# A change to a kernel

A Trainium2 kernel in raw Bass. Each change is traced through the code before it is run; then its result is given, and at the end why.

## The inputs

From the reference program:

~~~python
kernel_name = 'mk_xattn_ffn_d1_seqx_r4_665f51'
~~~

The reference program's inputs, by name, type and shape:

~~~text
x: float32 [16, 256, 256]
ctx_1024: float32 [16, 256, 256]
L0_xattn_Wq: float32 [256, 256]
L0_xattn_bq: float32 [256]
L0_xattn_Wk: float32 [256, 256]
L0_xattn_bk: float32 [256]
L0_xattn_Wv: float32 [256, 256]
L0_xattn_bv: float32 [256]
L0_ffn_Wg: float32 [256, 8]
L0_ffn_W1: float32 [8, 256, 1024]
L0_ffn_b1: float32 [8, 1024]
L0_ffn_W2: float32 [8, 1024, 256]
L0_ffn_b2: float32 [8, 256]
~~~

## The kernel

This version passes the check below. Parts that the changes do not touch are left out, as marked.

~~~python
import math
from contextlib import ExitStack
import numpy as np
import concourse.bass as bass
from concourse import mybir
F32 = mybir.dt.float32
F16 = mybir.dt.float16
BF16 = mybir.dt.bfloat16
I32 = mybir.dt.int32
ALU = mybir.AluOpType
ACT = mybir.ActivationFunctionType
AX = mybir.AxisListType
P = 128
def build(nc, x_d, ctx_d, wq_d, bq_d, wk_d, bk_d, wv_d, bv_d, wg_d, w1_d, b1_d, w2_d, b2_d, out_d):
    B, S, D = x_d.shape
    E, _, FF = w1_d.shape
    N = B * S
    K = max(N * 2 // E, 1)
    NT = N // P
    TP = 4
    NP = NT // TP
    PT_ = TP * P
    DC = D // P
    FC = FF // P
    KT = K // P
    SC = S // P
    EPS = 1e-5
    XS = 4.0
    AS = 16.0
    QS = XS * AS
    PS = 4096.0
    FS = 256.0
    SCORE = 1.0 / (QS * QS * math.sqrt(D))
    BITS = 30
    ROUNDS = BITS // 2
    UNROLL = 3
    HOTS = 4
    KEEP = 5
    SPLIT = 2
    NOWHERE = float(N)
    with ExitStack() as stack:
        def sb(name, shape, dt=F32):
            return stack.enter_context(nc.sbuf_tensor(name, shape, dt))
        def sem(name):
            return stack.enter_context(nc.semaphore(name))
        rows_d = nc.dram_tensor("rows_d", [N, D + E], F32).ap()
# ... lines 47 to 64 left out
        wg = sb("wg", [P, DC, E])
# ... lines 66 to 71 left out
        xres = sb("xres", [P, NT, D])
        ctx = sb("ctx", [P, TP, D])
        xn = sb("xn", [P, TP, D])
        xn2 = sb("xn2", [P, TP, D])
        st1 = sb("st1", [P, TP, 6]); mv1 = sb("mv1", [P, TP, 2])
        rstd1 = sb("rstd1", [P, TP]); nmr1 = sb("nmr1", [P, TP])
        st2 = sb("st2", [P, TP, 6]); mv2 = sb("mv2", [P, TP, 2])
        rstd2 = sb("rstd2", [P, TP]); nmr2 = sb("nmr2", [P, TP])
        xT = [sb(f"xT{i}", [P, DC, PT_], F16) for i in "hl"]
        cT = [sb(f"cT{i}", [P, DC, PT_], F16) for i in "hl"]
        qT = [sb(f"qT{i}", [P, DC, PT_], F16) for i in "hl"]
        kT = [sb(f"kT{i}", [P, DC, PT_], F16) for i in "hl"]
        v = [sb(f"v{i}", [P, TP, D], F16) for i in "hl"]
        prob = sb("prob", [P, TP, S])
        pT = [sb(f"pT{i}", [P, SC, PT_], F16) for i in "hl"]
        nmax = sb("nmax", [P, TP]); nbias = sb("nbias", [P, TP])
        rsum = sb("rsum", [P, TP]); rinv = sb("rinv", [P, TP]); rinvs = sb("rinvs", [P, TP])
        xn2T = sb("xn2T", [P, DC, PT_])
        logit = sb("logit", [P, NT, E])
        gate = sb("gate", [P, NT, E])
        HT = NT // 2
# ... lines 93 to 118 left out
        b1e = sb("b1e", [P, FC])
        b2e = sb("b2e", [P, D])
        g32 = sb("g32", [P, 2, PT_])
        hid = [xres[:, i * NT // 2:(i + 1) * NT // 2, :].bitcast(F16).rearrange("p t d -> p (t d)")
               .rearrange("p (f k) -> p f k", f=FC) for i in range(2)]
        yt = sb("yt", [P, 2, D])
        yo = sb("yo", [P, KT, D])
        bank = [stack.enter_context(nc.psum_tensor(f"bank{i}", [P, 2, 512], F32)) for i in range(4)]
        A_, B_, C_, D_ = bank
        names = """ld_x0 ld_x1 ld_w ld_wg ld_b ld_bv ld_b2 ld_ctx const0 const1 const2 and_s same_s
            w_hi_s w_lo_s b_tr b_col b_qk
            ln1_st ln1_mv ln1_eps ln1_rstd ln1_mr ln1_nmr xn_rdy xbv
            x_tr x_hi x_lo c_tr c_hi c_lo q_mm q_hi q_lo k_mm k_hi k_lo v_mm v_hi v_lo
            s_mm s_max s_nb s_exp s_ri s_ris p_tr p_hi p_lo o_mm o_ev
            ln2_st ln2_mv ln2_eps ln2_rstd ln2_mr ln2_nmr xn2_rdy st_x1 st_xn
            x2_tr x2_ev l_mm l_ev
            gate_r st_gate key_tr key_ev init_s srch_tr srch_cmp srch_mm srch_sel srch_base srch_step
            kq_s kq_mm above_s tot_s pref_mm pos_a pos_s split_i early_s
            lo_s hot_s hie_s hi_s val_s id_mm id_ev ids_s_ idss_s gat_a gat_b ge_s ex_tr ex_hi ex_lo
# ... lines 138 to 142 left out
        def phase_a(engine, body):
            for n in range(MID0):
                body(n, n)
            with engine.Fori(MID0, MID1 + 1) as n:
                body(n, None)
            for n in range(MID1 + 1, NP + 2):
                body(n, n)
        def runs(n, k, shift):
            return k is None or 0 <= k - shift < NP
        def tiles(n):
            return bass.ds(n * TP, TP)
        @block.sync
        def _(sp):
            xv = x_d.rearrange("b (c p) d -> p (b c) d", p=P)
            cv = ctx_d.rearrange("b (c p) d -> p (b c) d", p=P)
            ov = out_d.rearrange("b (c p) d -> p (b c) d", p=P)
            rv = rows_d.rearrange("(t p) d -> p t d", p=P)
            sp.dma_start(xres[:, 0:TP, :], xv[:, 0:TP, :]).then_inc(s["ld_x0"], 16)
            sp.dma_start(ctx[:, :, :], cv[:, 0:TP, :]).then_inc(s["ld_ctx"], 16)
            for i, w_d in enumerate((wq_d, wk_d, wv_d)):
                sp.dma_start(w_raw[:, i], w_d.rearrange("(c p) e -> p c e", p=P)).then_inc(s["ld_w"], 16)
            sp.dma_start(brow[0:NB1, :], b1_d.rearrange("e (f p) -> (e f) p", p=P)).then_inc(s["ld_b"], 16)
            sp.dma_start(brow[NB1:NB1 + DC, :], bq_d.rearrange("(f p) -> f p", p=P)).then_inc(s["ld_b"], 16)
            sp.dma_start(brow[NB1 + DC:NB1 + 2 * DC, :], bk_d.rearrange("(f p) -> f p", p=P)).then_inc(s["ld_b"], 16)
            sp.dma_start(xres[:, TP:NT, :], xv[:, TP:NT, :]).then_inc(s["ld_x1"], 16)
            sp.dma_start(wg[:, :, :], wg_d.rearrange("(c p) e -> p c e", p=P)).then_inc(s["ld_wg"], 16)
            for t in range(TP):
                sp.dma_start(bv_bc[:, t, :], bv_d.partition_broadcast(P)).then_inc(s["ld_bv"], 16)
            for e in range(E):
                sp.dma_start(b2_bc[:, e, :], b2_d[e, :].partition_broadcast(P)).then_inc(s["ld_b2"], 16)
            sp.dma_start(w1r[:, :, :], w1_d[0].rearrange("(c p) f -> p c f", p=P)).then_inc(s["ld_w1"], 16)
            sp.dma_start(w2r[:, :, :], w2_d[0].rearrange("(c p) f -> p c f", p=P)).then_inc(s["ld_w2"], 16)
            def body(n, k):
                if runs(n, k, -1):
                    sp.wait_ge(s["c_tr"], n + 1)
                    sp.dma_start(ctx[:, :, :], cv[:, tiles(n + 1), :]).then_inc(s["ld_ctx"], 16)
                if runs(n, k, 2):
                    sp.wait_ge(s["xn2_rdy"], TP * (n - 1))
                    sp.dma_start(rv[:, tiles(n - 2), 0:D], xn2[:, :, :]).then_inc(s["st_xn"], 16)
                if runs(n, k, 1):
                    sp.wait_ge(s["o_ev"], TP * n)
                    sp.dma_start(ov[:, tiles(n - 1), :], xres[:, tiles(n - 1), :]).then_inc(s["st_x1"], 16)
            phase_a(sp, body)
            sp.wait_ge(s["gate_r"], 1)
# ... lines 187 to 192 left out
            sp.wait_ge(s["sc_done"], 16 * KT * E)
            sp.wait_ge(s["st_x1"], 16 * NP)
            sp.wait_ge(s["st_xn"], 16 * NP)
            sp.wait_ge(s["st_gate"], 16)
        @block.gpsimd
        def _(pool):
            pool.memset(ident[:], 0.0).then_inc(s["const0"], 1)
            pool.memset(before16[:], 1.0).then_inc(s["const0"], 1)
            pool.memset(pick[:], 0.0).then_inc(s["const0"], 1)
            pool.wait_ge(s["const0"], 3)
            pool.affine_select(out=ident[:], in_=ident[:], compare_op=ALU.not_equal, fill=1.0, base=0,
                               pattern=[[-1, P]], channel_multiplier=1).then_inc(s["const1"], 1)
            pool.affine_select(out=before16[:], in_=before16[:], compare_op=ALU.is_gt, fill=0.0, base=0,
                               pattern=[[1, P]], channel_multiplier=-1).then_inc(s["const1"], 1)
            pool.affine_select(out=pick[:], in_=pick[:], compare_op=ALU.not_equal, fill=1.0, base=0,
                               pattern=[[-1, E]], channel_multiplier=1).then_inc(s["const1"], 1)
            pool.memset(mhalf[:], -0.5).then_inc(s["const1"], 1)
            pool.memset(eps[:], EPS).then_inc(s["const1"], 1)
            pool.memset(minus[:], -1.0).then_inc(s["const1"], 1)
            pool.memset(ones16[:], 1.0).then_inc(s["const1"], 1)
            pool.memset(onesf[:], 1.0).then_inc(s["const1"], 1)
            def ln_scale(mv, rstd, nmr, a, n):
                pool.tensor_tensor(rstd[:], mv[:, :, 1], eps[:], ALU.add).then_inc(s[a + "_eps"], 1)
                pool.wait_ge(s[a + "_eps"], n + 1)
                pool.tensor_tensor(rstd[:], rstd[:], mhalf[:], ALU.pow).then_inc(s[a + "_rstd"], 1)
                pool.wait_ge(s[a + "_rstd"], n + 1)
                pool.tensor_tensor(nmr[:], mv[:, :, 0], rstd[:], ALU.mult).then_inc(s[a + "_mr"], 1)
                pool.wait_ge(s[a + "_mr"], n + 1)
                pool.tensor_tensor(nmr[:], nmr[:], minus[:], ALU.mult).then_inc(s[a + "_nmr"], 1)
            def ln1(n, first=False):
                pool.wait_ge(s["ln1_mv"], TP * (n + 1))
                if not first:
                    pool.wait_ge(s["xn_rdy"], TP * n)
                ln_scale(mv1, rstd1, nmr1, "ln1", n)
            def add_bv(n):
                pool.wait_ge(s["xn_rdy"], TP * (n + 1))
                pool.tensor_tensor(xres[:, tiles(n), :], xres[:, tiles(n), :], bv_bc[:], ALU.add).then_inc(s["xbv"], 1)
# ... lines 230 to 233 left out
            def body(n, k):
                if runs(n, k, -1):
                    ln1(n + 1)
                    add_bv(n + 1)
                if runs(n, k, 1):
                    pool.wait_ge(s["ln2_mv"], TP * n)
                    if k != 1:
                        pool.wait_ge(s["xn2_rdy"], TP * (n - 1))
                    ln_scale(mv2, rstd2, nmr2, "ln2", n - 1)
                if k == 1:
                    pool.iota(apart[:], [[1, P]], base=P, channel_multiplier=-1).then_inc(s["const2"], 1)
                    pool.iota(iota16[:], [[1, P], [0, NT]], base=0, channel_multiplier=0, allow_small_or_imprecise_dtypes=True).then_inc(s["const2"], 1)
                    pool.iota(iota8[:], [[0, NT], [1, KT]], base=0, channel_multiplier=0, allow_small_or_imprecise_dtypes=True).then_inc(s["const2"], 1)
                    pool.iota(tileno[:], [[1, NT], [0, KT]], base=0, channel_multiplier=0, allow_small_or_imprecise_dtypes=True).then_inc(s["const2"], 1)
                    pool.iota(partno[:], [[0, 1]], base=0, channel_multiplier=1, allow_small_or_imprecise_dtypes=True).then_inc(s["const2"], 1)
            phase_a(pool, body)
            rows_out = out_d.rearrange("b s d -> (b s) d")
            def gather(e, first):
                pool.wait_ge(s["ids_s_"], e + 1)
                if not first:
                    pool.wait_ge(s["ex_tr"], 4 * e)
                    pool.wait_ge(s["ge_s"], e)
                    pool.wait_ge(s["tick_g"], e)
                pool.tensor_tensor(pool_tick[:, 0:1], eps[:, 0:1], eps[:, 0:1], ALU.add).then_inc(s["tick_g"], 1)
                for t in range(KT):
                    pool.indirect_dma_start(out=ex[:, t, :], out_offset=None, in_=rows_d,
                                            in_offset=bass.IndirectOffsetOnAxis(ap=ids[:, t:t + 1], axis=0)
                                            ).then_inc(s["gat_a"] if t < KT // 2 else s["gat_b"], 16)
            def scatter(e, first):
                if not first:
                    pool.wait_ge(s["sc_done"], 16 * KT * e)
                for t in range(KT):
                    pool.wait_ge(s["y_o"], KT * e + t + 1)
                    if not first:
                        pool.wait_ge(s["tick_s"], KT * (e - 1) + t + 1)
                    pool.tensor_tensor(pool_tick[:, t + 1:t + 2], eps[:, 0:1], eps[:, 0:1], ALU.add).then_inc(s["tick_s"], 1)
                    pool.indirect_dma_start(out=rows_out, out_offset=bass.IndirectOffsetOnAxis(ap=ids_s[:, t:t + 1], axis=0),
                                            in_=yo[:, t, :], in_offset=None, compute_op=ALU.add).then_inc(s["sc_done"], 16)
            pool.wait_ge(s["st_xn"], 16 * NP)
            pool.wait_ge(s["st_gate"], 16)
            gather(0, True)
            pool.wait_ge(s["st_x1"], 16 * NP)
            gather(1, False)
            scatter(0, True)
# ... lines 278 to 282 left out
        def _(act):
            def hi(dst, src, mm, done, count, scale=1.0, bias=0.0, func=ACT.Identity):
                act.wait_ge(s[mm], count)
                act.activation(dst, src, func, bias=bias, scale=scale).then_inc(s[done], 1)
            def apply_ln(dst, rstd, nmr, a, n, done):
                act.wait_ge(s[a + "_nmr"], n + 1)
                for t in range(TP):
                    act.activation(dst[:, t, :], xres[:, bass.ds(n * TP + t, 1), :].rearrange("p o d -> p (o d)"), ACT.Identity,
                                   bias=nmr[:, t:t + 1], scale=rstd[:, t:t + 1]).then_inc(s[done], 1)
            def w1_hi(e, c):
                act.activation(w1[0][:, c], w1r[:, c], ACT.Copy, scale=FS).then_inc(s["w1_hi_s"], 1)
            apply_ln(xn, rstd1, nmr1, "ln1", 0, "xn_rdy")
            act.wait_ge(s["ld_w"], 48)
            act.activation(w_hi[:], w_raw[:], ACT.Copy, scale=AS).then_inc(s["w_hi_s"], 1)
            act.wait_ge(s["b_tr"], 1)
            act.activation(bcol[:], A_[:, 1, 0:NB1 + 2 * DC], ACT.Copy).then_inc(s["b_col"], 1)
            hi(xT[0][:], D_[:], "x_tr", "x_hi", 1, scale=XS)
            hi(cT[0][:], C_[:], "c_tr", "c_hi", 1, scale=XS)
            act.wait_ge(s["b_qk"], 1)
            def body(n, k):
                if runs(n, k, 0):
                    for c in range(DC):
                        act.wait_ge(s["q_mm"], DC * n + c + 1)
                        if k != 0 and c == 0:
                            act.wait_ge(s["s_mm"], n)
                        act.activation(qT[0][:, c, :], A_[:, c, :], ACT.Identity, bias=bqk[:, c:c + 1]).then_inc(s["q_hi"], 1)
                    for c in range(DC):
                        act.wait_ge(s["k_mm"], DC * n + c + 1)
                        act.activation(kT[0][:, c, :], D_[:, c, :], ACT.Identity, bias=bqk[:, DC + c:DC + c + 1]).then_inc(s["k_hi"], 1)
                if runs(n, k, 1):
                    if k != 1:
                        act.wait_ge(s["o_mm"], TP * (n - 1))
                    hi(pT[0][:], B_[:], "p_tr", "p_hi", n)
                if runs(n, k, 2):
                    if k != 2:
                        act.wait_ge(s["x2_tr"], n - 2)
                        act.wait_ge(s["st_xn"], 16 * (n - 2))
                    apply_ln(xn2, rstd2, nmr2, "ln2", n - 2, "xn2_rdy")
                if runs(n, k, -1):
                    act.wait_ge(s["x_tr"], n + 1)
                    apply_ln(xn, rstd1, nmr1, "ln1", n + 1, "xn_rdy")
                if runs(n, k, 0):
                    act.wait_ge(s["v_mm"], n + 1)
                    if k != 0:
                        act.wait_ge(s["o_mm"], TP * n)
                    act.activation(v[0][:], A_[:].rearrange("p a (b d) -> p (a b) d", d=D), ACT.Identity).then_inc(s["v_hi"], 1)
                if runs(n, k, 2):
                    act.wait_ge(s["x2_tr"], n - 1)
                    if k != 2:
                        act.wait_ge(s["l_mm"], n - 2)
                    act.activation(xn2T[:], C_[:], ACT.Copy).then_inc(s["x2_ev"], 1)
                if runs(n, k, -1):
                    hi(xT[0][:], D_[:], "x_tr", "x_hi", n + 2, scale=XS)
                    hi(cT[0][:], C_[:], "c_tr", "c_hi", n + 2, scale=XS)
                if k == NP:
                    act.wait_ge(s["ld_w1"], 16)
                    for c in range(DC):
                        w1_hi(0, c)
                if runs(n, k, 0):
                    act.wait_ge(s["s_nb"], n + 1)
                    if k != 0:
                        act.wait_ge(s["p_tr"], n)
                        act.wait_ge(s["s_ri"], n)
                    for t in range(TP):
                        act.activation(prob[:, t, :], B_[:, t // 2, (t % 2) * S:(t % 2 + 1) * S], ACT.Exp,
                                       bias=nbias[:, t:t + 1], scale=SCORE,
                                       accum_out=rsum[:, t:t + 1]).then_inc(s["s_exp"], 1)
            phase_a(act, body)
            act.wait_ge(s["l_ev"], NP)
            act.activation(gate[:], logit[:], ACT.Sigmoid).then_inc(s["gate_r"], 1)
            act.wait_ge(s["key_tr"], 1)
            act.activation(keyT[:], A_[:, 0, 0:2 * P].rearrange("p (a b) -> p a b", a=2), ACT.Copy).then_inc(s["key_ev"], 1)
            def ex_hi(e, i):
                act.wait_ge(s["ex_tr"], 4 * e + i + 1)
                act.activation(exT[0][:, i % 2, (i // 2) * 512:(i // 2 + 1) * 512], D_[:, i % 2, :],
                               ACT.Copy, scale=XS).then_inc(s["ex_hi"], 1)
            def layer1(e, first):
                act.wait_ge(s["b1e_s"], e + 1)
# ... lines 361 to 399 left out
        def _(dve):
            def stats(n, st, mv, a, src_ready, need):
                if src_ready is not None:
                    dve.wait_ge(s[src_ready], need)
                dve.memset(dve_tick[:], 0.0)
                for t in range(TP):
                    dve.bn_stats(st[:, t, :], xres[:, bass.ds(n * TP + t, 1), :].rearrange("p o d -> p (o d)")).then_inc(s[a + "_st"], 1)
                dve.wait_ge(s[a + "_st"], TP * (n + 1))
                dve.memset(dve_tick[:], 0.0)
                for t in range(TP):
                    dve.bn_aggr(mv[:, t, :], st[:, t, :]).then_inc(s[a + "_mv"], 1)
            def lo(dst, src, hi_, ready, count, done, scale=None):
                dve.wait_ge(s[ready], count)
                if scale is None:
                    dve.tensor_tensor(dst, src, hi_, ALU.subtract).then_inc(s[done], 1)
                else:
                    dve.scalar_tensor_tensor(dst, src, scale, hi_, ALU.mult, ALU.subtract).then_inc(s[done], 1)
            def w1_lo(e, j):
                c, half = j // 2, slice((j % 2) * (FF // 2), (j % 2 + 1) * (FF // 2))
                dve.wait_ge(s["w1_hi_s"], DC * e + c + 1)
                dve.scalar_tensor_tensor(w1[1][:, c, half], w1r[:, c, half], FS, w1[0][:, c, half],
                                         ALU.mult, ALU.subtract).then_inc(s["w1_lo_s"], 1)
            def search_constants():
                dve.wait_ge(s["const2"], 5)
                dve.tensor_scalar(apart[:], apart[:], E - 1, None, ALU.bitwise_and).then_inc(s["and_s"], 1)
                dve.wait_ge(s["and_s"], 1)
                dve.tensor_scalar(same16[:], apart[:], 0.0, None, ALU.is_equal).then_inc(s["same_s"], 1)
                dve.wait_ge(s["same_s"], 1)
                dve.wait_ge(s["const1"], 8)
                dve.tensor_tensor(order16[:, 0], same16[:], before16[:], ALU.mult).then_inc(s["early_s"], 1)
                dve.tensor_copy(order16[:, 1:4], same16[:, :].unsqueeze(1).broadcast_to([P, 3, P])).then_inc(s["early_s"], 1)
                for c in range(3):
                    dve.memset(steps[:, c:c + 1], (c + 1) << (BITS - 2)).then_inc(s["init_s"], 1)
                    dve.memset(trial[:, c:c + 1], (c + 1) << (BITS - 2)).then_inc(s["init_s"], 1)
                dve.memset(cand[:, 3:4], 0.0).then_inc(s["init_s"], 1)
            dve.wait_ge(s["ld_x0"], 16)
            stats(0, st1, mv1, "ln1", None, 0)
            lo(w_lo[:].rearrange("p a b c -> p (a b c)"), w_raw[:].rearrange("p a b c -> p (a b c)"), w_hi[:].rearrange("p a b c -> p (a b c)"), "w_hi_s", 1, "w_lo_s", AS)
            dve.wait_ge(s["b_col"], 1)
            dve.tensor_scalar(bqk[:], bcol[:, NB1:], QS, None, ALU.mult).then_inc(s["b_qk"], 1)
            dve.wait_ge(s["b_qk"], 1)
            lo(xT[1][:], D_[:], xT[0][:], "x_hi", 1, "x_lo", XS)
            dve.wait_ge(s["ld_x1"], 16)
            def body(n, k):
                if runs(n, k, 0):
                    lo(cT[1][:], C_[:], cT[0][:], "c_hi", n + 1, "c_lo", XS)
                if runs(n, k, -1):
                    dve.wait_ge(s["ln1_nmr"], n + 1)
                    stats(n + 1, st1, mv1, "ln1", None, 0)
                if runs(n, k, 0):
                    for c in range(DC):
                        dve.wait_ge(s["q_hi"], DC * n + c + 1)
                        dve.scalar_tensor_tensor(qT[1][:, c, :], A_[:, c, :], bqk[:, c:c + 1], qT[0][:, c, :], ALU.add, ALU.subtract).then_inc(s["q_lo"], 1)
                if runs(n, k, 1):
                    dve.wait_ge(s["s_exp"], TP * n)
                    dve.reciprocal(rinv[:], rsum[:]).then_inc(s["s_ri"], 1)
                    dve.wait_ge(s["s_ri"], n)
                    dve.tensor_scalar(rinvs[:], rinv[:], 1.0 / QS, None, ALU.mult).then_inc(s["s_ris"], 1)
                if runs(n, k, 0):
                    for c in range(DC):
                        dve.wait_ge(s["k_hi"], DC * n + c + 1)
                        dve.scalar_tensor_tensor(kT[1][:, c, :], D_[:, c, :], bqk[:, DC + c:DC + c + 1], kT[0][:, c, :], ALU.add, ALU.subtract).then_inc(s["k_lo"], 1)
                if runs(n, k, 1):
                    lo(pT[1][:], B_[:], pT[0][:], "p_hi", n, "p_lo")
                if runs(n, k, 1):
                    dve.wait_ge(s["xbv"], n)
                    dve.wait_ge(s["s_ris"], n)
                    for t in range(TP):
                        if t % 2 == 0:
                            dve.wait_ge(s["o_mm"], TP * (n - 1) + t + 2)
                        xt = xres[:, bass.ds((n - 1) * TP + t, 1), :].rearrange("p o d -> p (o d)")
                        dve.scalar_tensor_tensor(xt, B_[:, t // 2, (t % 2) * D:(t % 2 + 1) * D], rinvs[:, t:t + 1], xt,
                                                 ALU.mult, ALU.add).then_inc(s["o_ev"], 1)
                if runs(n, k, 0):
                    lo(v[1][:], A_[:].rearrange("p a (b d) -> p (a b) d", d=D), v[0][:], "v_hi", n + 1, "v_lo")
                if runs(n, k, -1):
                    lo(xT[1][:], D_[:], xT[0][:], "x_hi", n + 2, "x_lo", XS)
                if runs(n, k, 2):
                    dve.wait_ge(s["l_mm"], n - 1)
                    dve.tensor_copy(logit[:, tiles(n - 2), :], C_[:, 0, 0:TP * E].rearrange("p (t e) -> p t e", e=E)).then_inc(s["l_ev"], 1)
                if runs(n, k, 1):
                    if k != 1:
                        dve.wait_ge(s["ln2_nmr"], n - 1)
                    stats(n - 1, st2, mv2, "ln2", "o_ev", TP * n)
                if k == NP:
                    for j in range(4):
                        w1_lo(0, j)
                    search_constants()
                if runs(n, k, 0):
                    dve.wait_ge(s["s_mm"], n + 1)
                    dve.tensor_reduce(nmax[:], B_[:].rearrange("p a (b k) -> p (a b) k", k=S), AX.X, ALU.max, negate=True).then_inc(s["s_max"], 1)
                    if k != 0:
                        dve.wait_ge(s["s_exp"], TP * n)
                    dve.wait_ge(s["s_max"], n + 1)
                    dve.tensor_scalar(nbias[:], nmax[:], SCORE, math.log(PS), ALU.mult, ALU.add).then_inc(s["s_nb"], 1)
            phase_a(dve, body)
            dve.wait_ge(s["init_s"], 7)
            dve.wait_ge(s["key_ev"], 1)
            with dve.Fori(0, ROUNDS // UNROLL) as i:
                for j in range(UNROLL):
                    r = i * UNROLL + j
                    dve.wait_ge(s["srch_tr"], r)
                    for c in range(3):
                        dve.tensor_scalar(junk[:, c], keyT[:], trial[:, c:c + 1].bitcast(F32), None, ALU.is_ge, ALU.add,
                                          accum_out=cnt[:, c:c + 1]).then_inc(s["srch_cmp"], 1)
                    dve.tensor_scalar(steps[:], steps[:], 2, None, ALU.logical_shift_right).then_inc(s["srch_step"], 1)
                    dve.wait_ge(s["srch_mm"], r + 1)
                    dve.scalar_tensor_tensor(cand[:, 0:3], A_[:, 1, 0:3], float(K), trial[:].bitcast(F32), ALU.is_ge, ALU.mult).then_inc(s["srch_sel"], 1)
                    dve.wait_ge(s["srch_sel"], r + 1)
                    dve.tensor_reduce(cand[:, 3:4], cand[:], AX.X, ALU.max).then_inc(s["srch_base"], 1)
                    dve.wait_ge(s["srch_step"], r + 1)
                    dve.wait_ge(s["srch_base"], r + 1)
                    dve.tensor_tensor(trial[:], steps[:], cand[:, 3:4].bitcast(I32).broadcast_to([P, 3]), ALU.bitwise_or).then_inc(s["srch_tr"], 1)
            dve.tensor_scalar(kth_q[:], pick[:], cand[:, 3:4], None, ALU.mult).then_inc(s["kq_s"], 1)
            for a, op in enumerate((ALU.is_gt, ALU.is_equal)):
                for h in range(2):
# ... lines 516 to 528 left out
            dve.wait_ge(s["pos_s"], 1)
            dve.tensor_scalar(loi[:], pos[:], P - 1, None, ALU.bitwise_and).then_inc(s["split_i"], 1)
            dve.tensor_scalar(hii[:], pos[:], int(math.log2(P)), None, ALU.logical_shift_right).then_inc(s["split_i"], 1)
            dve.wait_ge(s["split_i"], 2)
            def places(e, first):
                if not first:
                    dve.wait_ge(s["id_mm"], e)
                dve.tensor_copy(lo_e[:], loi[:, :, bass.ds(e, 1)].rearrange("p t o -> p (t o)")).then_inc(s["lo_s"], 1)
                dve.tensor_copy(hi_e[:], hii[:, :, bass.ds(e, 1)].rearrange("p t o -> p (t o)")).then_inc(s["hie_s"], 1)
                dve.wait_ge(s["hie_s"], e + 1)
                dve.tensor_tensor(inhi[:], iota8[:], hi_e[:, :].unsqueeze(2).broadcast_to([P, NT, KT]), ALU.is_equal).then_inc(s["hi_s"], 1)
                dve.wait_ge(s["hi_s"], e + 1)
                dve.tensor_tensor(val[:, :, 0, :], inhi[:], tileno[:], ALU.mult).then_inc(s["val_s"], 1)
                dve.tensor_scalar(val[:, :, 1, :], inhi[:], partno[:, 0:1], None, ALU.mult).then_inc(s["val_s"], 1)
                dve.wait_ge(s["lo_s"], e + 1)
            def onehot(k0, k1):
                dve.tensor_tensor(oneh[:, k0:k1, :], iota16[:, k0:k1, :], lo_e[:, :].unsqueeze(1).broadcast_to([P, k1 - k0, NT]),
                                  ALU.is_equal).then_inc(s["hot_s"], 1)
            def read_list(e, first, from_=D_):
                dve.wait_ge(s["id_mm"], e + 1)
                if not first:
                    dve.wait_ge(s["ids_s_"], e)
                dve.tensor_copy(idp[:], from_[:, 0, 0:2 * KT].rearrange("p (a t) -> p a t", a=2)).then_inc(s["id_ev"], 1)
            def ids_of(e, first):
                dve.wait_ge(s["id_ev"], e + 1)
                if not first:
                    dve.wait_ge(s["idss_s"], e)
                dve.scalar_tensor_tensor(ids[:], idp[:, 0, :], float(P), idp[:, 1, :], ALU.mult, ALU.add).then_inc(s["ids_s_"], 1)
            def keep(e, first):
                dve.wait_ge(s["gat_a"], 8 * KT * (e + 1))
                dve.wait_ge(s["gat_b"], 8 * KT * (e + 1))
                if not first:
                    dve.wait_ge(s["y_o"], KT * e)
                    dve.wait_ge(s["sc_done"], 16 * KT * e)
                dve.tensor_copy(ids_s[:], ids[:]).then_inc(s["idss_s"], 1)
                dve.tensor_copy(ge[:], ex[:, :, bass.ds(D + e, 1)].rearrange("p t o -> p (t o)")).then_inc(s["ge_s"], 1)
                dve.tensor_copy(b2e[:], b2_bc[:, bass.ds(e, 1), :].rearrange("p o d -> p (o d)")).then_inc(s["b2e_s"], 1)
            def b1_of(e, first):
                if not first:
                    dve.wait_ge(s["h_hi"], 2 * FC * e)
                dve.tensor_copy(b1e[:], bcol[:, bass.ds(e * FC, FC)]).then_inc(s["b1e_s"], 1)
            def w2_split(e, j, first):
                rows = slice(j * (FC // 4), (j + 1) * (FC // 4))
                if j == 0:
                    dve.wait_ge(s["ld_w2"], 16 * (e + 1))
                    if not first:
                        dve.wait_ge(s["y_mm"], KT * e)
                dve.tensor_scalar(w2[0][:, rows], w2r[:, rows], FS, None, ALU.mult).then_inc(s["w2_hi_s"], 1)
                dve.wait_ge(s["w2_hi_s"], 4 * e + j + 1)
                dve.scalar_tensor_tensor(w2[1][:, rows], w2r[:, rows], FS, w2[0][:, rows],
                                         ALU.mult, ALU.subtract).then_inc(s["w2_lo_s"], 1)
            def ex_lo(e, i):
                dve.wait_ge(s["ex_hi"], 4 * e + i + 1)
                span = slice((i // 2) * 512, (i // 2 + 1) * 512)
                dve.scalar_tensor_tensor(exT[1][:, i % 2, span], D_[:, i % 2, :], XS, exT[0][:, i % 2, span],
                                         ALU.mult, ALU.subtract).then_inc(s["ex_lo"], 1)
# ... lines 585 to 621 left out
            def onehots():
                for j in range(HOTS):
                    onehot(P // HOTS * j, P // HOTS * (j + 1))
# ... lines 625 to 629 left out
            onehots()
            dve.wait_ge(s["ld_b2"], 16 * E)
            for i in range(2):
                ex_lo(0, i)
# ... lines 634 to 639 left out
        def _(pe):
            def pairs(out, lhs, rhs, chunks):
                terms = [(a, b, c) for c in range(chunks) for a, b in ((0, 0), (0, 1), (1, 0))]
                for i, (a, b, c) in enumerate(terms):
                    last = pe.matmul(out, lhs(a, c), rhs(b, c), start=i == 0, stop=i == len(terms) - 1)
                return last
            def transposes(out, src, tiles_, chunks):
                for t in range(tiles_):
                    for c in range(chunks):
                        last = pe.transpose(out[:, c, t * P:(t + 1) * P], src[:, t, c * P:(c + 1) * P], ident[:])
                return last
            wsp = [w_hi, w_lo]
            pe.wait_ge(s["const1"], 4)
            pe.wait_ge(s["xn_rdy"], TP)
            transposes(D_, xn, TP, DC).then_inc(s["x_tr"], 1)
            pe.wait_ge(s["ld_ctx"], 16)
            transposes(C_, ctx, TP, DC).then_inc(s["c_tr"], 1)
            pe.wait_ge(s["ld_b"], 48)
            NR = NB1 + 2 * DC
            pe.transpose(A_[:, 1, 0:NR], brow[:], ident[0:NR, 0:NR]).then_inc(s["b_tr"], 1)
            pe.wait_ge(s["w_lo_s"], 1)
            pe.wait_ge(s["ld_wg"], 16)
            pe.wait_ge(s["b_col"], 1)
            def body(n, k):
                if runs(n, k, 0):
                    pe.wait_ge(s["x_lo"], n + 1)
                    if k != 0:
                        pe.wait_ge(s["v_lo"], n)
                    for e in range(DC):
                        pairs(A_[:, e, :], lambda a, d: wsp[a][:, 0, d, e * P:(e + 1) * P],
                              lambda b, d: xT[b][:, d, :], DC).then_inc(s["q_mm"], 1)
                    pe.wait_ge(s["c_lo"], n + 1)
                    for e in range(DC):
                        pairs(D_[:, e, :], lambda a, d: wsp[a][:, 1, d, e * P:(e + 1) * P],
                              lambda b, d: cT[b][:, d, :], DC).then_inc(s["k_mm"], 1)
                if runs(n, k, 1):
                    pe.wait_ge(s["s_exp"], TP * n)
                    transposes(B_, prob, TP, SC).then_inc(s["p_tr"], 1)
                if runs(n, k, 0):
                    pe.wait_ge(s["q_lo"], DC * (n + 1))
                    for t in range(TP):
                        last = pairs(A_[:, t // 2, (t % 2) * D:(t % 2 + 1) * D], lambda a, d: cT[a][:, d, t * P:(t + 1) * P],
                                     lambda b, d: wsp[b][:, 2, d, :], DC)
                    last.then_inc(s["v_mm"], 1)
                if runs(n, k, 1):
                    pe.wait_ge(s["p_lo"], n)
                    pe.wait_ge(s["v_lo"], n)
                    for t in range(TP):
                        pairs(B_[:, t // 2, (t % 2) * D:(t % 2 + 1) * D], lambda a, c: pT[a][:, c, t * P:(t + 1) * P],
                              lambda b, c: v[b][:, (t // SC) * SC + c, :], SC).then_inc(s["o_mm"], 1)
                if runs(n, k, 2):
                    pe.wait_ge(s["xn2_rdy"], TP * (n - 1))
                    transposes(C_, xn2, TP, DC).then_inc(s["x2_tr"], 1)
                if runs(n, k, -1):
                    pe.wait_ge(s["xn_rdy"], TP * (n + 2))
                    pe.wait_ge(s["k_lo"], DC * (n + 1))
                    transposes(D_, xn, TP, DC).then_inc(s["x_tr"], 1)
                if runs(n, k, 2):
                    pe.wait_ge(s["x2_ev"], n - 1)
                    for t in range(TP):
                        for d in range(DC):
                            last = pe.matmul(C_[:, 0, t * E:(t + 1) * E], xn2T[:, d, t * P:(t + 1) * P], wg[:, d, :],
                                             start=d == 0, stop=d == DC - 1)
                    last.then_inc(s["l_mm"], 1)
                if runs(n, k, 0):
                    pe.wait_ge(s["q_lo"], DC * (n + 1))
                    pe.wait_ge(s["k_lo"], DC * (n + 1))
                    if k != 0:
                        pe.wait_ge(s["o_ev"], TP * n)
                    for t in range(TP):
                        b0 = (t // SC) * S
                        last = pairs(B_[:, t // 2, (t % 2) * S:(t % 2 + 1) * S], lambda a, e: qT[a][:, e, t * P:(t + 1) * P],
                                     lambda b, e: kT[b][:, e, b0:b0 + S], DC)
                    last.then_inc(s["s_mm"], 1)
                if runs(n, k, -1):
                    pe.wait_ge(s["ld_ctx"], 16 * (n + 2))
                    if k is None or k >= 2:
                        pe.wait_ge(s["l_ev"], n - 1)
                    transposes(C_, ctx, TP, DC).then_inc(s["c_tr"], 1)
            phase_a(pe, body)
            pe.wait_ge(s["gate_r"], 1)
            for h in range(2):
                last = pe.transpose(A_[:, 0, h * P:(h + 1) * P], gate[:, h * HT:(h + 1) * HT, :].rearrange("p t e -> p (t e)"), ident[:])
            last.then_inc(s["key_tr"], 1)
            pe.wait_ge(s["same_s"], 1)
            with pe.Fori(0, ROUNDS // UNROLL) as i:
                for j in range(UNROLL):
                    r = i * UNROLL + j
                    pe.wait_ge(s["srch_cmp"], 3 * (r + 1))
                    pe.matmul(A_[:, 1, 0:3], same16[:], cnt[:], start=True, stop=True).then_inc(s["srch_mm"], 1)
            pe.wait_ge(s["kq_s"], 1)
            pe.wait_ge(s["key_ev"], 1)
            pe.matmul(A_[:, 0, 0:E], onesf[:], kth_q[:], start=True, stop=True).then_inc(s["kq_mm"], 1)
            pe.wait_ge(s["tot_s"], 4)
            pe.wait_ge(s["early_s"], 2)
# ... lines 735 to 738 left out
            pe.wait_ge(s["above_s"], 2)
            pe.matmul(B_[:, 0, :], before16[:], above[:].rearrange("p a t e -> p (a t e)"), start=False, stop=True).then_inc(s["pref_mm"], 1)
            def list_of(e, first, to=D_):
                pe.wait_ge(s["val_s"], 2 * (e + 1))
                if not first:
                    pe.wait_ge(s["id_ev"], e)
                pe.wait_ge(s["hot_s"], HOTS * (e + 1))
                for t in range(NT):
                    last = pe.matmul(to[:, 0, 0:2 * KT], oneh[:, :, t], val[:, t].rearrange("p a j -> p (a j)"),
                                     start=t == 0, stop=t == NT - 1)
                last.then_inc(s["id_mm"], 1)
            def rows_T(e, i):
                pe.wait_ge(s["gat_a"] if i < 2 else s["gat_b"], 8 * KT * (e + 1))
                if i >= 2:
                    pe.wait_ge(s["ex_lo"], 4 * e + i - 1)
                for j in range(4):
                    last = pe.transpose(D_[:, i % 2, j * P:(j + 1) * P], ex[:, (i // 2) * 4 + j, (i % 2) * P:(i % 2 + 1) * P], ident[:])
                last.then_inc(s["ex_tr"], 1)
            def expert(e, first, next1, next2):
                pe.wait_ge(s["w1_lo_s"], 4 * (e + 1))
# ... lines 759 to 795 left out
INS = ["x", "ctx_1024", "L0_xattn_Wq", "L0_xattn_bq", "L0_xattn_Wk", "L0_xattn_bk", "L0_xattn_Wv", "L0_xattn_bv",
       "L0_ffn_Wg", "L0_ffn_W1", "L0_ffn_b1", "L0_ffn_W2", "L0_ffn_b2"]
def kernel(**inputs):
# ... lines 799 to 802 left out
    for name in INS:
        a = np.ascontiguousarray(inputs[name])
        arrays[f"in_{name}"] = a
        args.append(nc.dram_tensor(f"in_{name}", a.shape, mybir.dt.from_np(a.dtype), kind="ExternalInput").ap())
    out = nc.dram_tensor("out", inputs["x"].shape, F32, kind="ExternalOutput").ap()
# ... lines 808 to 811 left out
~~~

## The check

Each version is built for the chip and then run in the instruction-level simulator with its race detector on. The run must end, and the outputs must be finite and agree with the reference within bounds. A version can fail by a data race, a semaphore race, a deadlock, NaN or inf, wrong values, a read of memory that it has not written, or a refusal by the build. The simulator fills memory that was never written with NaN and refuses most reads of bytes that still belong to an earlier tile.

## Change 1, to the kernel above

~~~diff
--- before.py
+++ after.py
@@ -125,7 +125,7 @@
         yo = sb("yo", [P, KT, D])
         bank = [stack.enter_context(nc.psum_tensor(f"bank{i}", [P, 2, 512], F32)) for i in range(4)]
         A_, B_, C_, D_ = bank
-        names = """ld_x0 ld_x1 ld_w ld_wg ld_b ld_bv ld_b2 ld_ctx const0 const1 const2 and_s same_s
+        names = """ld_x0 ld_x1 ld_x2 ld_w ld_wg ld_b ld_bv ld_b2 ld_ctx const0 const1 const2 and_s same_s
             w_hi_s w_lo_s b_tr b_col b_qk
             ln1_st ln1_mv ln1_eps ln1_rstd ln1_mr ln1_nmr xn_rdy xbv
             x_tr x_hi x_lo c_tr c_hi c_lo q_mm q_hi q_lo k_mm k_hi k_lo v_mm v_hi v_lo
@@ -164,10 +164,11 @@
             sp.dma_start(brow[0:NB1, :], b1_d.rearrange("e (f p) -> (e f) p", p=P)).then_inc(s["ld_b"], 16)
             sp.dma_start(brow[NB1:NB1 + DC, :], bq_d.rearrange("(f p) -> f p", p=P)).then_inc(s["ld_b"], 16)
             sp.dma_start(brow[NB1 + DC:NB1 + 2 * DC, :], bk_d.rearrange("(f p) -> f p", p=P)).then_inc(s["ld_b"], 16)
-            sp.dma_start(xres[:, TP:NT, :], xv[:, TP:NT, :]).then_inc(s["ld_x1"], 16)
-            sp.dma_start(wg[:, :, :], wg_d.rearrange("(c p) e -> p c e", p=P)).then_inc(s["ld_wg"], 16)
+            sp.dma_start(xres[:, TP:2 * TP, :], xv[:, TP:2 * TP, :]).then_inc(s["ld_x1"], 16)
             for t in range(TP):
                 sp.dma_start(bv_bc[:, t, :], bv_d.partition_broadcast(P)).then_inc(s["ld_bv"], 16)
+            sp.dma_start(wg[:, :, :], wg_d.rearrange("(c p) e -> p c e", p=P)).then_inc(s["ld_wg"], 16)
+            sp.dma_start(xres[:, 2 * TP:NT, :], xv[:, 2 * TP:NT, :]).then_inc(s["ld_x2"], 16)
             for e in range(E):
                 sp.dma_start(b2_bc[:, e, :], b2_d[e, :].partition_broadcast(P)).then_inc(s["ld_b2"], 16)
             sp.dma_start(w1r[:, :, :], w1_d[0].rearrange("(c p) f -> p c f", p=P)).then_inc(s["ld_w1"], 16)
@@ -291,14 +292,19 @@
                                    bias=nmr[:, t:t + 1], scale=rstd[:, t:t + 1]).then_inc(s[done], 1)
             def w1_hi(e, c):
                 act.activation(w1[0][:, c], w1r[:, c], ACT.Copy, scale=FS).then_inc(s["w1_hi_s"], 1)
-            apply_ln(xn, rstd1, nmr1, "ln1", 0, "xn_rdy")
+            hi(cT[0][:], C_[:], "c_tr", "c_hi", 1, scale=XS)
             act.wait_ge(s["ld_w"], 48)
             act.activation(w_hi[:], w_raw[:], ACT.Copy, scale=AS).then_inc(s["w_hi_s"], 1)
+            apply_ln(xn, rstd1, nmr1, "ln1", 0, "xn_rdy")
             act.wait_ge(s["b_tr"], 1)
             act.activation(bcol[:], A_[:, 1, 0:NB1 + 2 * DC], ACT.Copy).then_inc(s["b_col"], 1)
             hi(xT[0][:], D_[:], "x_tr", "x_hi", 1, scale=XS)
-            hi(cT[0][:], C_[:], "c_tr", "c_hi", 1, scale=XS)
             act.wait_ge(s["b_qk"], 1)
+            def x1_ln(n, k):
+                if k != 2:
+                    act.wait_ge(s["x2_tr"], n - 2)
+                    act.wait_ge(s["st_xn"], 16 * (n - 2))
+                apply_ln(xn2, rstd2, nmr2, "ln2", n - 2, "xn2_rdy")
             def body(n, k):
                 if runs(n, k, 0):
                     for c in range(DC):
@@ -312,12 +318,11 @@
                 if runs(n, k, 1):
                     if k != 1:
                         act.wait_ge(s["o_mm"], TP * (n - 1))
+                    if k == NP:
+                        x1_ln(n, k)
                     hi(pT[0][:], B_[:], "p_tr", "p_hi", n)
-                if runs(n, k, 2):
-                    if k != 2:
-                        act.wait_ge(s["x2_tr"], n - 2)
-                        act.wait_ge(s["st_xn"], 16 * (n - 2))
-                    apply_ln(xn2, rstd2, nmr2, "ln2", n - 2, "xn2_rdy")
+                if runs(n, k, 2) and k != NP:
+                    x1_ln(n, k)
                 if runs(n, k, -1):
                     act.wait_ge(s["x_tr"], n + 1)
                     apply_ln(xn, rstd1, nmr1, "ln1", n + 1, "xn_rdy")
@@ -439,12 +444,13 @@
             dve.tensor_scalar(bqk[:], bcol[:, NB1:], QS, None, ALU.mult).then_inc(s["b_qk"], 1)
             dve.wait_ge(s["b_qk"], 1)
             lo(xT[1][:], D_[:], xT[0][:], "x_hi", 1, "x_lo", XS)
-            dve.wait_ge(s["ld_x1"], 16)
             def body(n, k):
                 if runs(n, k, 0):
                     lo(cT[1][:], C_[:], cT[0][:], "c_hi", n + 1, "c_lo", XS)
                 if runs(n, k, -1):
                     dve.wait_ge(s["ln1_nmr"], n + 1)
+                    if k == 0 or k == 1:
+                        dve.wait_ge(s[("ld_x1", "ld_x2")[k]], 16)
                     stats(n + 1, st1, mv1, "ln1", None, 0)
                 if runs(n, k, 0):
                     for c in range(DC):
@@ -474,13 +480,16 @@
                     lo(v[1][:], A_[:].rearrange("p a (b d) -> p (a b) d", d=D), v[0][:], "v_hi", n + 1, "v_lo")
                 if runs(n, k, -1):
                     lo(xT[1][:], D_[:], xT[0][:], "x_hi", n + 2, "x_lo", XS)
-                if runs(n, k, 2):
+                if runs(n, k, 2) and k not in (NP - 1, NP):
                     dve.wait_ge(s["l_mm"], n - 1)
                     dve.tensor_copy(logit[:, tiles(n - 2), :], C_[:, 0, 0:TP * E].rearrange("p (t e) -> p t e", e=E)).then_inc(s["l_ev"], 1)
                 if runs(n, k, 1):
                     if k != 1:
                         dve.wait_ge(s["ln2_nmr"], n - 1)
                     stats(n - 1, st2, mv2, "ln2", "o_ev", TP * n)
+                if runs(n, k, 2) and k == NP:
+                    dve.wait_ge(s["l_mm"], n - 1)
+                    dve.tensor_copy(logit[:, tiles(n - 2), :], C_[:, 0, 0:TP * E].rearrange("p (t e) -> p t e", e=E)).then_inc(s["l_ev"], 1)
                 if k == NP:
                     for j in range(4):
                         w1_lo(0, j)
@@ -492,6 +501,9 @@
                         dve.wait_ge(s["s_exp"], TP * n)
                     dve.wait_ge(s["s_max"], n + 1)
                     dve.tensor_scalar(nbias[:], nmax[:], SCORE, math.log(PS), ALU.mult, ALU.add).then_inc(s["s_nb"], 1)
+                if runs(n, k, 2) and k == NP - 1:
+                    dve.wait_ge(s["l_mm"], n - 1)
+                    dve.tensor_copy(logit[:, tiles(n - 2), :], C_[:, 0, 0:TP * E].rearrange("p (t e) -> p t e", e=E)).then_inc(s["l_ev"], 1)
             phase_a(dve, body)
             dve.wait_ge(s["init_s"], 7)
             dve.wait_ge(s["key_ev"], 1)
@@ -650,72 +662,82 @@
                 return last
             wsp = [w_hi, w_lo]
             pe.wait_ge(s["const1"], 4)
-            pe.wait_ge(s["xn_rdy"], TP)
-            transposes(D_, xn, TP, DC).then_inc(s["x_tr"], 1)
             pe.wait_ge(s["ld_ctx"], 16)
             transposes(C_, ctx, TP, DC).then_inc(s["c_tr"], 1)
             pe.wait_ge(s["ld_b"], 48)
             NR = NB1 + 2 * DC
             pe.transpose(A_[:, 1, 0:NR], brow[:], ident[0:NR, 0:NR]).then_inc(s["b_tr"], 1)
+            pe.wait_ge(s["xn_rdy"], TP)
+            transposes(D_, xn, TP, DC).then_inc(s["x_tr"], 1)
             pe.wait_ge(s["w_lo_s"], 1)
-            pe.wait_ge(s["ld_wg"], 16)
             pe.wait_ge(s["b_col"], 1)
+            def project_qk(n, k):
+                pe.wait_ge(s["x_lo"], n + 1)
+                if k != 0:
+                    pe.wait_ge(s["v_lo"], n)
+                for e in range(DC):
+                    pairs(A_[:, e, :], lambda a, d: wsp[a][:, 0, d, e * P:(e + 1) * P],
+                          lambda b, d: xT[b][:, d, :], DC).then_inc(s["q_mm"], 1)
+                pe.wait_ge(s["c_lo"], n + 1)
+                for e in range(DC):
+                    pairs(D_[:, e, :], lambda a, d: wsp[a][:, 1, d, e * P:(e + 1) * P],
+                          lambda b, d: cT[b][:, d, :], DC).then_inc(s["k_mm"], 1)
+            def transpose_p(n, k):
+                pe.wait_ge(s["s_exp"], TP * n)
+                transposes(B_, prob, TP, SC).then_inc(s["p_tr"], 1)
+            def project_v(n, k):
+                pe.wait_ge(s["q_lo"], DC * (n + 1))
+                for t in range(TP):
+                    last = pairs(A_[:, t // 2, (t % 2) * D:(t % 2 + 1) * D], lambda a, d: cT[a][:, d, t * P:(t + 1) * P],
+                                 lambda b, d: wsp[b][:, 2, d, :], DC)
+                last.then_inc(s["v_mm"], 1)
+            def attend(n, k):
+                pe.wait_ge(s["p_lo"], n)
+                pe.wait_ge(s["v_lo"], n)
+                for t in range(TP):
+                    pairs(B_[:, t // 2, (t % 2) * D:(t % 2 + 1) * D], lambda a, c: pT[a][:, c, t * P:(t + 1) * P],
+                          lambda b, c: v[b][:, (t // SC) * SC + c, :], SC).then_inc(s["o_mm"], 1)
+            def transpose_x1(n, k):
+                if k is not None and k >= NP:
+                    pe.wait_ge(s["l_ev"], n - 2)
+                pe.wait_ge(s["xn2_rdy"], TP * (n - 1))
+                transposes(C_, xn2, TP, DC).then_inc(s["x2_tr"], 1)
+            def transpose_x(n, k):
+                pe.wait_ge(s["xn_rdy"], TP * (n + 2))
+                pe.wait_ge(s["k_lo"], DC * (n + 1))
+                transposes(D_, xn, TP, DC).then_inc(s["x_tr"], 1)
+            def router(n, k):
+                if k == 2:
+                    pe.wait_ge(s["ld_wg"], 16)
+                pe.wait_ge(s["x2_ev"], n - 1)
+                for t in range(TP):
+                    for d in range(DC):
+                        last = pe.matmul(C_[:, 0, t * E:(t + 1) * E], xn2T[:, d, t * P:(t + 1) * P], wg[:, d, :],
+                                         start=d == 0, stop=d == DC - 1)
+                last.then_inc(s["l_mm"], 1)
+            def score(n, k):
+                pe.wait_ge(s["q_lo"], DC * (n + 1))
+                pe.wait_ge(s["k_lo"], DC * (n + 1))
+                if k != 0:
+                    pe.wait_ge(s["o_ev"], TP * n)
+                for t in range(TP):
+                    b0 = (t // SC) * S
+                    last = pairs(B_[:, t // 2, (t % 2) * S:(t % 2 + 1) * S], lambda a, e: qT[a][:, e, t * P:(t + 1) * P],
+                                 lambda b, e: kT[b][:, e, b0:b0 + S], DC)
+                last.then_inc(s["s_mm"], 1)
+            def transpose_ctx(n, k):
+                pe.wait_ge(s["ld_ctx"], 16 * (n + 2))
+                if k is None or k >= 2:
+                    pe.wait_ge(s["l_ev"], n - 1)
+                transposes(C_, ctx, TP, DC).then_inc(s["c_tr"], 1)
+            STEPS = ((project_qk, 0), (transpose_p, 1), (project_v, 0), (attend, 1), (transpose_x1, 2), (transpose_x, -1),
+                     (router, 2), (score, 0), (transpose_ctx, -1))
+            LAST = ((project_qk, 0), (transpose_p, 1), (project_v, 0), (attend, 1), (transpose_x1, 2), (score, 0), (router, 2))
+            AFTER = ((transpose_p, 1), (transpose_x1, 2), (attend, 1), (router, 2))
             def body(n, k):
-                if runs(n, k, 0):
-                    pe.wait_ge(s["x_lo"], n + 1)
-                    if k != 0:
-                        pe.wait_ge(s["v_lo"], n)
-                    for e in range(DC):
-                        pairs(A_[:, e, :], lambda a, d: wsp[a][:, 0, d, e * P:(e + 1) * P],
-                              lambda b, d: xT[b][:, d, :], DC).then_inc(s["q_mm"], 1)
-                    pe.wait_ge(s["c_lo"], n + 1)
-                    for e in range(DC):
-                        pairs(D_[:, e, :], lambda a, d: wsp[a][:, 1, d, e * P:(e + 1) * P],
-                              lambda b, d: cT[b][:, d, :], DC).then_inc(s["k_mm"], 1)
-                if runs(n, k, 1):
-                    pe.wait_ge(s["s_exp"], TP * n)
-                    transposes(B_, prob, TP, SC).then_inc(s["p_tr"], 1)
-                if runs(n, k, 0):
-                    pe.wait_ge(s["q_lo"], DC * (n + 1))
-                    for t in range(TP):
-                        last = pairs(A_[:, t // 2, (t % 2) * D:(t % 2 + 1) * D], lambda a, d: cT[a][:, d, t * P:(t + 1) * P],
-                                     lambda b, d: wsp[b][:, 2, d, :], DC)
-                    last.then_inc(s["v_mm"], 1)
-                if runs(n, k, 1):
-                    pe.wait_ge(s["p_lo"], n)
-                    pe.wait_ge(s["v_lo"], n)
-                    for t in range(TP):
-                        pairs(B_[:, t // 2, (t % 2) * D:(t % 2 + 1) * D], lambda a, c: pT[a][:, c, t * P:(t + 1) * P],
-                              lambda b, c: v[b][:, (t // SC) * SC + c, :], SC).then_inc(s["o_mm"], 1)
-                if runs(n, k, 2):
-                    pe.wait_ge(s["xn2_rdy"], TP * (n - 1))
-                    transposes(C_, xn2, TP, DC).then_inc(s["x2_tr"], 1)
-                if runs(n, k, -1):
-                    pe.wait_ge(s["xn_rdy"], TP * (n + 2))
-                    pe.wait_ge(s["k_lo"], DC * (n + 1))
-                    transposes(D_, xn, TP, DC).then_inc(s["x_tr"], 1)
-                if runs(n, k, 2):
-                    pe.wait_ge(s["x2_ev"], n - 1)
-                    for t in range(TP):
-                        for d in range(DC):
-                            last = pe.matmul(C_[:, 0, t * E:(t + 1) * E], xn2T[:, d, t * P:(t + 1) * P], wg[:, d, :],
-                                             start=d == 0, stop=d == DC - 1)
-                    last.then_inc(s["l_mm"], 1)
-                if runs(n, k, 0):
-                    pe.wait_ge(s["q_lo"], DC * (n + 1))
-                    pe.wait_ge(s["k_lo"], DC * (n + 1))
-                    if k != 0:
-                        pe.wait_ge(s["o_ev"], TP * n)
-                    for t in range(TP):
-                        b0 = (t // SC) * S
-                        last = pairs(B_[:, t // 2, (t % 2) * S:(t % 2 + 1) * S], lambda a, e: qT[a][:, e, t * P:(t + 1) * P],
-                                     lambda b, e: kT[b][:, e, b0:b0 + S], DC)
-                    last.then_inc(s["s_mm"], 1)
-                if runs(n, k, -1):
-                    pe.wait_ge(s["ld_ctx"], 16 * (n + 2))
-                    if k is None or k >= 2:
-                        pe.wait_ge(s["l_ev"], n - 1)
-                    transposes(C_, ctx, TP, DC).then_inc(s["c_tr"], 1)
+                for step, shift in LAST if k == NP - 1 else AFTER if k is not None and k >= NP else STEPS:
+                    if runs(n, k, shift):
+                        step(n, k)
             phase_a(pe, body)
             pe.wait_ge(s["gate_r"], 1)
             for h in range(2):
~~~

### Trace

1. Hunks in order.
 - `names`: adds semaphore `ld_x2`.
 - sync prologue: the `xres` load is split into tiles TP to 2·TP (`ld_x1`) and 2·TP to NT (`ld_x2`); the `wg` load moves after `bv_bc`.
 - ACT prologue: `cT[0]` from `C_` and `w_hi` now come before `apply_ln`. `x1_ln` is factored out, and at k == NP it runs before the `p_hi` step.
 - DVE: the `ld_x1` wait moves into the body (k 0 and 1). The logit copy (reads `C_`, increments `l_ev`) goes after `nbias` at NP-1 and after the second stats at NP.
 - PE: ctx and bias transposes come before the x transpose. The body becomes tables STEPS, LAST and AFTER. `ld_wg` is waited for at k == 2, and a new `l_ev` wait sits in `transpose_x1` at k >= NP.

2. Sizes. `rows_T` uses two groups of four tiles, so KT = 8. The key transposes need HT·E = 128, and K = 2N/E = 1024 gives E = 8, NT = 32, NP = 8. `phase_a` covers n = 0..9. MID0 and MID1 are in left-out lines 138 to 142. In the `Fori`, `runs` is always true, so MID0 >= 2 and MID1 <= 6; n = 7, 8, 9 are therefore unrolled with concrete k.

3. Prologue: does the new order close a cycle? ACT first waits `c_tr` 1. PE reaches that after `const1` 4 and `ld_ctx` 16, neither of which needs ACT. ACT then does `w_hi` after `ld_w` 48, then `apply_ln`, which needs `ln1_nmr` 1. That comes from Pool after DVE `stats(0)`, which waits only `ld_x0`. DVE's `w_lo` follows `w_hi_s`. PE's bias transpose needs only `ld_b` 48, then PE waits `xn_rdy` 4. ACT next takes `b_tr`, then `x_tr`. PE waits `w_lo_s` and `b_col`, both reached. No cycle.

4. Prologue banks. `C_` is read by ACT (`c_hi` 1) and then by DVE (`c_lo` 1, which waits `c_hi`). The next PE write to `C_` is `transpose_ctx` at n = 0, after `project_qk` waited `c_lo` 1. `A_[:, 1]` is read by ACT for `b_col`, and PE waits `b_col` before the q matmuls. `D_` goes x_tr, x_hi, x_lo, then the k matmuls, which follow `x_lo` 1. The Trainium skill's PSUM page says two engines must be ordered per bank and quadrant; each handover here has a wait.

5. Next ctx load: sync waits `c_tr` n+1 before rewriting `ctx`. At n = 0 that is count 1, now reached earlier but still attached to PE's last transpose. The second `ld_ctx` DMA cannot be in flight with the first, since `c_tr` 1 follows `ld_ctx` 16.

6. Split x load: which reads touch tiles 4 to 31? DVE at n = 0 runs `stats(1)` on tiles 4 to 7, after `ld_x1` 16. At n = 1 `stats(2)` reads tiles 8 to 11 after `ld_x2` 16; later stats follow on the same queue. ACT's `apply_ln` follows `ln1_nmr`, hence the stats. Pool's `add_bv` follows `xn_rdy`. k = 0 and 1 are concrete because MID0 >= 2. Each semaphore has a single DMA with increment 16, so no partial sums mix.

7. `wg`: the only printed reader is `router`, first at n = 2, with `if k == 2: pe.wait_ge(s["ld_wg"], 16)`. This works only if n = 2 is unrolled, that is MID0 >= 3. MID0 is unseen. The old code's `k != 2` tests on ACT treat k = 2 as concrete, with zero-valued waits skipped there. This fits MID0 >= 3 but does not prove it. Were MID0 equal to 2, the read of `wg` would have no `ld_wg` wait. Left as residual risk.

8. Middle trip, n = 4: STEPS lists project_qk, p, v, attend, x1, x, router, score, ctx, the same order and waits as the removed block. `transpose_x1` skips its new wait as k is None or below NP. The `C_` write there is covered by `project_qk` waiting `c_lo` 5, whose ctx transpose waited for `l_ev` of the trip before.

9. n = 7 on PE (LAST): `transpose_x1` needs `xn2_rdy` 24 and writes `C_`. The last `C_` readers were c_lo 8, waited for in `project_qk`, and `l_ev` 5, waited for by `transpose_ctx` at n = 6 (n-1 = 5). Score waits `o_ev` 28, which DVE gives before the moved copy. Router waits `x2_ev` 6; ACT gives it after `x2_tr` 6 and `l_mm` 5. DVE waits `s_mm` 8, writes `nbias`, then waits `l_mm` 6. Score precedes router on PE and neither needs `l_ev` 6, so no cycle. `transpose_x` and `transpose_ctx` are absent from LAST, and n+1 = 8 would fail `runs` anyway.

10. n = 8. ACT: `o_mm` 28, then `x1_ln` waits `x2_tr` 6, `st_xn` 96 and `ln2_nmr` 7. PE gave `x2_tr` 6 at n = 7. Sync at n = 7 stored tile group 5 after `xn2_rdy` 24, giving 96. Pool at n = 7 gave `ln2_nmr` 7 after `ln2_mv` 28 and `xn2_rdy` 24. `xn2_rdy` 28 results. PE: transpose_p after `s_exp` 32, then `l_ev` 6 (DVE at end of n = 7) and `xn2_rdy` 28, then transposes. ACT's `p_hi` 8 follows `x1_ln`, DVE gives `p_lo` 8, and PE attends. ACT copies `C_` after `x2_tr` 7 and `l_mm` 6; router follows `x2_ev` 7. DVE evacuates o, runs `stats(7)` after `ln2_nmr` 7, then waits `l_mm` 7. All reachable.

11. Did moving the n = 7 logit copy lose an order? Formerly `l_ev` 6 came before the second stats on DVE, so `xn2_rdy` 28 implied it. Now it does not, but `pe.wait_ge(s["l_ev"], n - 2)` supplies 6 directly at n = 8, and 7 at n = 9.

12. n = 8 buffers: Pool rewrites `rstd2` and `nmr2` only after `xn2_rdy` 28, so the early `x1_ln` reads intact values. DVE rewrites `mv2` after `ln2_nmr` 7. `xn2T` is rewritten after `l_mm` 6.

13. n = 9: `runs(…, 1)` fails, so ACT takes the other `x1_ln` branch: `x2_tr` 7, `st_xn` 112 and `ln2_nmr` 8. Pool gave the last at n = 8 from `ln2_mv` 32. PE needs `l_ev` 7 and `xn2_rdy` 32, then router after `x2_ev` 8. DVE at k = 9 passes `k not in (NP - 1, NP)` and copies after `l_mm` 8, so `l_ev` ends at 8 = NP and the gate proceeds. Copies occur once for each n from 2 to 9, none doubled.

14. `w1_hi` and `w1_lo` at k = 8: ACT reaches `w1_hi` after `x2_ev` 7, independent of DVE's wait on `l_mm` 7. The left-out parts of layer1, layer2 and expert start after these and see the same final counts. Lambdas are consumed inside `pairs`, so loop variables are current.

15. Forecast: no fault in the printed lines. The riskiest access is PE's `C_` write at n = 8 and 9 against the delayed logit copy, closed by the new `l_ev` wait. The remaining doubt is MID0 for `ld_wg`. A pass is expected.

Verdict before the run: it passes the check (chance of passing: 88 in 100).

### Result

The version passed the check.

## Why change 1 passed

A near version failed with a semaphore race:

~~~text
SemaphoreRace: DVE (I-1362) waits for semaphore $101 ld_x1 >= 16, which can be met by SP (I-60) (incremented it to 16) and also by SP (I-66) (incremented it to 32): on hardware the wait may pass after either.
~~~

From that version to this one:

~~~diff
--- before.py
+++ after.py
@@ -126,5 +126,5 @@
         bank = [stack.enter_context(nc.psum_tensor(f"bank{i}", [P, 2, 512], F32)) for i in range(4)]
         A_, B_, C_, D_ = bank
-        names = """ld_x0 ld_x1 ld_w ld_wg ld_b ld_bv ld_b2 ld_ctx const0 const1 const2 and_s same_s
+        names = """ld_x0 ld_x1 ld_x2 ld_w ld_wg ld_b ld_bv ld_b2 ld_ctx const0 const1 const2 and_s same_s
             w_hi_s w_lo_s b_tr b_col b_qk
             ln1_st ln1_mv ln1_eps ln1_rstd ln1_mr ln1_nmr xn_rdy xbv
@@ -169,5 +169,5 @@
                 sp.dma_start(bv_bc[:, t, :], bv_d.partition_broadcast(P)).then_inc(s["ld_bv"], 16)
             sp.dma_start(wg[:, :, :], wg_d.rearrange("(c p) e -> p c e", p=P)).then_inc(s["ld_wg"], 16)
-            sp.dma_start(xres[:, 2 * TP:NT, :], xv[:, 2 * TP:NT, :]).then_inc(s["ld_x1"], 16)
+            sp.dma_start(xres[:, 2 * TP:NT, :], xv[:, 2 * TP:NT, :]).then_inc(s["ld_x2"], 16)
             for e in range(E):
                 sp.dma_start(b2_bc[:, e, :], b2_d[e, :].partition_broadcast(P)).then_inc(s["ld_b2"], 16)
@@ -451,5 +451,5 @@
                     dve.wait_ge(s["ln1_nmr"], n + 1)
                     if k == 0 or k == 1:
-                        dve.wait_ge(s["ld_x1"], 16 * (k + 1))
+                        dve.wait_ge(s[("ld_x1", "ld_x2")[k]], 16)
                     stats(n + 1, st1, mv1, "ln1", None, 0)
                 if runs(n, k, 0):
@@ -699,4 +699,6 @@
                           lambda b, c: v[b][:, (t // SC) * SC + c, :], SC).then_inc(s["o_mm"], 1)
             def transpose_x1(n, k):
+                if k is not None and k >= NP:
+                    pe.wait_ge(s["l_ev"], n - 2)
                 pe.wait_ge(s["xn2_rdy"], TP * (n - 1))
                 transposes(C_, xn2, TP, DC).then_inc(s["x2_tr"], 1)
~~~

The easiest place to break was the split load of `xres`. Sync issues both DMAs with no wait between them, so neither is ordered before the other. The change gives each its own semaphore: tiles TP to 2·TP raise `ld_x1`, tiles 2·TP to NT raise `ld_x2`. DVE waits `s[("ld_x1", "ld_x2")[k]]` at 16 before `stats(n + 1, ...)`, so each wait has one DMA that can meet it.

The near version sent both to `ld_x1` and waited `16 * (k + 1)`. Its message names that: a DVE wait for `ld_x1 >= 16` "can be met by SP (I-60)" and also by SP (I-66), which are likely the two loads. The message states the rule; the Trainium skill's DMA page agrees, since completion is not FIFO per issuing engine and early increments of a second DMA can fill the count of the first.

The near version also lacked `pe.wait_ge(s["l_ev"], n - 2)` in `transpose_x1`. With the `l_ev` 6 copy now after `nbias` at NP-1, PE's write of `C_` at n = 8 would otherwise not be held behind DVE's read of it. That the near version would have met this next is not run.

On a chip. No chip run of this version is shown, and a pass in the simulator leaves that open.

The trace in hindsight. The forecast was right. Step 6 decided it: "Each semaphore has a single DMA with increment 16" is exactly what the near version broke. Step 11 closed the other difference, with `l_ev` 6 at n = 8 and 7 at n = 9.

Recounted: `o_mm` 28, `xn2_rdy` 24 and 28, `st_xn` 96 and 112, `ln2_nmr` 7 and 8, `l_ev` ending at 8 all hold.

Step 2's bounds on MID0 and MID1 and step 7 rested on left-out lines. The pass settles step 7's doubt for the checker: no unordered read of `wg` was reported. Step 14 touched left-out parts too.

To carry over. When one load is split into two DMAs issued without a wait between them, check that each part a consumer waits for separately has its own semaphore; and when a PSUM evacuation is moved later, check that the next writer of that bank waits for its count.
